# A change to a kernel

A Trainium2 kernel in Tile for eight cores. Each change is traced through the code before it is run; then its result is given, and at the end why.

## The inputs

From the reference program:

~~~python
kernel_name = 'mk_xattn_ffn_d1_seqx_r8_776fa1'
_drawn_inputs = setup_float32
def setup_float32(seed: int=0):
    np.random.seed(seed)
    _w = jnp.asarray
    def _rec_inputs():
        import jax
        import jax.numpy as jnp
        _rk = jax.random.key(0)
        x = 7.22e-05 + 1 * jax.random.normal(jax.random.fold_in(_rk, 1), (16, 128, 256), jnp.float32)
        _lenS = 128 - jax.random.randint(jax.random.fold_in(_rk, 7), (16,), 0, max(1, 128 // 4) + 1, jnp.int32)
        _lenS2 = 128 - jax.random.randint(jax.random.fold_in(_rk, 8), (16,), 0, max(1, 128 // 4) + 1, jnp.int32)
        _ctx_512P = jax.random.normal(jax.random.fold_in(_rk, 11), (16, 16, 64), jnp.float32)
        _ctx_512c = jax.random.dirichlet(jax.random.fold_in(_rk, 511), 0.3 * jnp.ones((16,), jnp.float32), (16, 128))
        _ctx_512t = jnp.einsum('bsk,bkd->bsd', _ctx_512c, _ctx_512P)
        _ctx_512t = _ctx_512t * jax.lax.rsqrt(jnp.mean(jnp.square(_ctx_512t)) + 1e-12) * 0.953939
        ctx_512 = -0.000514642 + 1.00011 * (_ctx_512t + 0.3 * jax.random.normal(jax.random.fold_in(_rk, 611), (16, 128, 64), jnp.float32))
        return (x, ctx_512)
    x, ctx_512 = _rec_inputs()
    def _L0_xattn_setup():
        import jax, jax.numpy as jnp
        import numpy as np
        import math
        NUM_Q_HEADS = 32
        NUM_KV_HEADS = 8
        key = jax.random.key(0)
        k1, k2, k3 = jax.random.split(key, 3)
        B, S, E = (2, 256, 256)
        kv_E = NUM_KV_HEADS * (E // NUM_Q_HEADS)
        q = jax.random.normal(k1, (B, S, E), dtype=jnp.float32)
        k = jax.random.normal(k2, (B, S, kv_E), dtype=jnp.float32)
        v = jax.random.normal(k3, (B, S, kv_E), dtype=jnp.float32)
        return {'q': q, 'k': k, 'v': v}
    _L0_xattn_all = _L0_xattn_setup()
    _L0_xattn_in = {k: v for k, v in _L0_xattn_all.items() if k in ()}
    del _L0_xattn_all
    def _L0_ffn_setup():
        import jax, jax.numpy as jnp
        import numpy as np
        NUM_ACT = 2
        key = jax.random.key(0)
        k1, k2, k3, k4, k5 = jax.random.split(key, 5)
        B, S, D, I, E = (4, 64, 256, 512, 8)
        x = jax.random.normal(k1, (B, S, D), dtype=jnp.float32)
        gate_w = jax.random.normal(k2, (E, D), dtype=jnp.float32) * 0.02
        w1 = jax.random.normal(k3, (E, I, D), dtype=jnp.float32) * 0.02
        w2 = jax.random.normal(k4, (E, D, I), dtype=jnp.float32) * 0.02
        w3 = jax.random.normal(k5, (E, I, D), dtype=jnp.float32) * 0.02
        return {'x': x, 'gate_w': gate_w, 'w1': w1, 'w2': w2, 'w3': w3}
    _L0_ffn_all = _L0_ffn_setup()
    _L0_ffn_in = {k: v for k, v in _L0_ffn_all.items() if k in ('gate_w', 'w1', 'w2', 'w3')}
    del _L0_ffn_all
    return {'x': x, 'ctx_512': ctx_512, 'L0_ffn_gate_w': _L0_ffn_in['gate_w'], 'L0_ffn_w1': _L0_ffn_in['w1'], 'L0_ffn_w2': _L0_ffn_in['w2'], 'L0_ffn_w3': _L0_ffn_in['w3']}
def setup_float32(seed=0):
    import zlib
    import numpy as np
    out = dict(_drawn_inputs(seed))
    spreads = {}
    factors = {'L0_ffn_gate_w': 5.254, 'L0_ffn_w1': 4.615, 'L0_ffn_w2': 4.568, 'L0_ffn_w3': 4.567}
    for name, (base, spread) in spreads.items():
        noise = np.random.default_rng([zlib.crc32(name.encode()), seed]).standard_normal(out[name].shape)
        drawn = base * np.exp(spread * noise) if base else spread * noise
        out[name] = jnp.asarray(drawn.astype(out[name].dtype))
    for name, factor in factors.items():
        out[name] = (out[name] * factor).astype(out[name].dtype)
    return out
def setup_inputs():
    return {k: jnp.asarray(v).astype(jnp.bfloat16) for k, v in setup_float32(0).items()}
~~~

## The kernel

This version passes the check below.

~~~python
import numpy as np
import ml_dtypes
from concourse import bass, mybir
AF = mybir.ActivationFunctionType
OP = mybir.AluOpType
AX = mybir.AxisListType
F32 = mybir.dt.float32
BF = mybir.dt.bfloat16
R8 = ("core_a", "core_b", "hbm")
def input_shard_spec():
    return {
        "x": (R8, None, None),
        "ctx_512": (R8, None, None),
        "L0_ffn_w1": (R8, None, None),
        "L0_ffn_w2": (R8, None, None),
        "L0_ffn_w3": (R8, None, None),
    }
def kernel(tc, ins, outs):
    nc = tc.nc
    x, ctx, gate = ins["x"], ins["ctx_512"], ins["L0_ffn_gate_w"]
    w1, w2, w3 = ins["L0_ffn_w1"], ins["L0_ffn_w2"], ins["L0_ffn_w3"]
    out = outs[0]
    V, A, T, G = nc.vector, nc.scalar, nc.tensor, nc.gpsimd
    idf = np.eye(128, dtype=np.float32)
    gm = np.zeros((128, 4), np.float32)
    for p in range(128):
        gm[p, (p // 8) % 4] = 1.0
    cbf_d = nc.inline_tensor(idf.astype(ml_dtypes.bfloat16), name="c_idb")
    cf_d = nc.inline_tensor(np.concatenate([idf, gm], 1).copy(), name="c_idf")
    from contextlib import ExitStack
    es = ExitStack()
    with es:
        sb = es.enter_context(tc.tile_pool(name="sb", bufs=1))
        wk = es.enter_context(tc.tile_pool(name="wk", bufs=2))
        xs = sb.tile([128, 2, 256], BF, name="xs")
        nc.sync.dma_start(out=xs[:], in_=x.rearrange("b p d -> p b d"))
        cs = sb.tile([128, 2, 64], BF, name="cs")
        nc.scalar.dma_start(out=cs[:], in_=ctx.rearrange("b p d -> p b d"))
        idb = sb.tile([128, 128], BF, name="idb")
        nc.sync.dma_start(out=idb[:], in_=cbf_d[:])
        cf = sb.tile([128, 132], F32, name="cf")
        nc.scalar.dma_start(out=cf[:], in_=cf_d[:])
        w1n = sb.tile([128, 4, 256], BF, name="w1n")
        w3n = sb.tile([128, 4, 256], BF, name="w3n")
        w2n = sb.tile([128, 2, 512], BF, name="w2n")
        nc.gpsimd.dma_start(out=w1n[:], in_=w1.rearrange("e (c p) d -> p (e c) d", p=128))
        nc.gpsimd.dma_start(out=w3n[:], in_=w3.rearrange("e (c p) d -> p (e c) d", p=128))
        nc.gpsimd.dma_start(out=w2n[:], in_=w2.rearrange("e (c p) i -> p (e c) i", p=128))
        gw = sb.tile([8, 256], BF, name="gw")
        nc.sync.dma_start(out=gw[:], in_=gate[:, :])
        ident = idb[:]
        identf = cf[:, 0:128]
        wmine = sb.tile([128, 3072], BF, name="wmine")
        wall = sb.tile([128, 8, 3072], BF, name="wall")
        qT = sb.tile([128, 2, 2, 128], BF, name="qT")
        kpad = sb.tile([128, 4, 2, 2, 128], BF, name="kpad")
        va = sb.tile([128, 2, 8, 9], BF, name="va")
        gT = sb.tile([128, 2, 8], F32, name="gT")
        x1 = sb.tile([128, 2, 256], F32, name="x1")
        xT = sb.tile([128, 2, 2, 128], BF, name="xT")
        xT32 = sb.tile([128, 2, 2, 128], F32, name="xT32")
        gatew = sb.tile([128, 2, 8], F32, name="gatew")
        def rstd_of(mv, n):
            r = wk.tile([128, 2], F32, name="rstd")
            A.activation(r[:, 0:n], mv, AF.Ln, bias=epst[:], scale=1.0)
            A.activation(r[:, 0:n], r[:, 0:n], AF.Exp, scale=-0.5)
            return r
        epst = sb.tile([128, 1], F32, name="epst")
        V.memset(epst[:], 1e-5)
        with tc.tile_pool(name="ps_tr", bufs=2, space=bass.MemoryType.PSUM) as ptr, \
             tc.tile_pool(name="ps_sc", bufs=2, space=bass.MemoryType.PSUM) as psc, \
             tc.tile_pool(name="ps_av", bufs=2, space=bass.MemoryType.PSUM) as pav:
            kd = sb.tile([128, 2, 8, 4, 8], BF, name="kd")
            csr = cs[:].rearrange("p b (k d) -> p b k d", d=8)
            for s in range(4):
                G.tensor_copy(kd[:, :, :, s, :], csr)
            V.memset(va[:], 1.0)
            V.tensor_copy(va[:, :, :, 0:8], csr)
            kps = ptr.tile([128, 2, 2, 128], BF, name="tr")
            for b in range(2):
                for hf in range(2):
                    T.transpose(kps[:, hf, b, :], kd[:, b, hf * 4:(hf + 1) * 4, :, :].rearrange("p k s d -> p (k s d)"), ident)
            for g in range(4):
                if g % 2:
                    V.tensor_scalar(kpad[:, g], kps[:], cf[:, 128 + g:129 + g], None, OP.mult)
                else:
                    A.activation(kpad[:, g], kps[:], AF.Copy, scale=cf[:, 128 + g:129 + g])
            mv = wk.tile([128, 2, 2], F32, name="mv")
            for b in range(2):
                st = wk.tile([128, 6], F32, name="st")
                V.bn_stats(st[:], xs[:, b, :])
                V.bn_aggr(mv[:, b, :], st[:])
            rs1 = rstd_of(mv[:, :, 1], 2)
            qps = ptr.tile([128, 2, 2, 128], BF, name="tr")
            for b in range(2):
                q = wk.tile([128, 256], BF, name="q")
                V.tensor_scalar(q[:], xs[:, b, :], mv[:, b, 0:1], rs1[:, b:b + 1], OP.subtract, OP.mult)
                for hf in range(2):
                    T.transpose(qps[:, hf, b, :], q[:, hf * 128:(hf + 1) * 128], ident)
            V.tensor_copy(qT[:], qps[:])
            wv = wmine[:]
            for wi, wn in ((0, w1n), (1, w3n)):
                for k in range(2):
                    tp = ptr.tile([128, 512], BF, name="tr")
                    for c in range(4):
                        T.transpose(tp[:, c * 128:(c + 1) * 128], wn[:, c, k * 128:(k + 1) * 128], ident)
                    V.tensor_copy(wv[:, wi * 1024 + k * 512: wi * 1024 + (k + 1) * 512], tp[:])
            for c2 in range(2):
                tp = ptr.tile([128, 2, 256], BF, name="tr")
                for c in range(2):
                    for k in range(2):
                        T.transpose(tp[:, c, k * 128:(k + 1) * 128], w2n[:, k, (c2 * 2 + c) * 128:(c2 * 2 + c + 1) * 128], ident)
                V.tensor_copy(wv[:, 2048 + c2 * 512: 2048 + (c2 + 1) * 512], tp[:])
            gps = ptr.tile([128, 2, 8], BF, name="tr")
            for k in range(2):
                T.transpose(gps[:, k, :], gw[:, k * 128:(k + 1) * 128], ident[0:8, 0:8])
            V.tensor_copy(gT[:], gps[:])
            with tc.collective(replica_groups=[list(range(8))], shared_outs=[wall[:]], sems=1) as cc:
                (recv,) = cc.sems
                inc = cc.remote_dma_broadcast_einops(wall[:], wmine[:], remote_sem=recv, repeat="R p f -> S p R f")
                cc.wait_inc(recv, inc, acquire=[wall[:]])
            for b in range(2):
                ops = pav.tile([128, 32, 9], F32, name="ops")
                for hf in range(2):
                    for rp in range(2):
                        sc = psc.tile([128, 2, 512], F32, name="sc")
                        for g in range(4):
                            for rr in range(2):
                                r = rp * 2 + rr
                                T.matmul(sc[:, rr, g * 128:(g + 1) * 128],
                                         kpad[32 * r:32 * r + 32, g, hf, b, :],
                                         qT[32 * r:32 * r + 32, hf, b, :],
                                         start=True, stop=True, tile_position=(32 * r, 0))
                        pT = wk.tile([128, 2, 512], BF, name="pT")
                        A.activation(pT[:], sc[:], AF.Exp, scale=float(1.0 / np.sqrt(8.0)))
                        for rr in range(2):
                            kh = hf * 4 + rp * 2 + rr
                            for g in range(4):
                                T.matmul(ops[:, kh * 4 + g, :], pT[:, rr, g * 128:(g + 1) * 128], va[:, b, kh, :], start=True, stop=True)
                rs = wk.tile([128, 32], F32, name="rs")
                V.reciprocal(rs[:], ops[:, :, 8])
                o = wk.tile([128, 32, 8], F32, name="o")
                V.tensor_tensor(o[:], ops[:, :, 0:8], rs[:].unsqueeze(2).to_broadcast([128, 32, 8]), OP.mult)
                V.tensor_tensor(x1[:, b, :], o[:].rearrange("p h d -> p (h d)"), xs[:, b, :], OP.add)
                mv2 = wk.tile([128, 2], F32, name="mv2")
                st2 = wk.tile([128, 6], F32, name="st2")
                V.bn_stats(st2[:], x1[:, b, :])
                V.bn_aggr(mv2[:], st2[:])
                r2 = rstd_of(mv2[:, 1:2], 1)
                xn = wk.tile([128, 256], F32, name="xn")
                V.tensor_scalar(xn[:], x1[:, b, :], mv2[:, 0:1], r2[:, 0:1], OP.subtract, OP.mult)
                xps = ptr.tile([128, 2, 128], F32, name="tr")
                for k in range(2):
                    T.transpose(xps[:, k, :], xn[:, k * 128:(k + 1) * 128], identf)
                V.tensor_copy(xT32[:, :, b, :], xps[:])
                A.copy(xT[:, :, b, :], xps[:])
                lg = ptr.tile([128, 8], F32, name="tr")
                for k in range(2):
                    T.matmul(lg[:], xT32[:, k, b, :], gT[:, k, :], start=(k == 0), stop=(k == 1))
                m8 = wk.tile([128, 8], F32, name="m8")
                V.max(m8[:], lg[:])
                nm = wk.tile([128, 1], F32, name="nm")
                V.tensor_scalar(nm[:], m8[:, 0:1], -1.0, None, OP.mult)
                ex = wk.tile([128, 8], F32, name="ex")
                A.activation(ex[:], lg[:], AF.Exp, bias=nm[:])
                mk = wk.tile([128, 8], F32, name="mk")
                V.tensor_scalar(mk[:], lg[:], m8[:, 1:2], None, OP.is_ge)
                gu = wk.tile([128, 8], F32, name="gu")
                V.tensor_tensor(gu[:], mk[:], ex[:], OP.mult)
                den = wk.tile([128, 1], F32, name="den")
                V.reduce_sum(den[:], gu[:], axis=AX.X)
                V.reciprocal(den[:], den[:])
                V.tensor_scalar(gatew[:, b, :], gu[:], den[:], None, OP.mult)
        acc = sb.tile([128, 2, 256], F32, name="acc")
        ob = sb.tile([128, 2, 256], BF, name="ob")
        with tc.tile_pool(name="ps_h", bufs=3, space=bass.MemoryType.PSUM) as ph, \
             tc.tile_pool(name="ps_y", bufs=2, space=bass.MemoryType.PSUM) as py:
            for e in range(8):
                we = wall[:, e, :]
                hT = wk.tile([128, 4, 256], BF, name="hT")
                for i2 in range(2):
                    h1 = ph.tile([128, 2, 256], F32, name="h1")
                    h3 = ph.tile([128, 2, 256], F32, name="h3")
                    for j in range(2):
                        i = i2 * 2 + j
                        for hh, base in ((h1, 0), (h3, 1024)):
                            for k in range(2):
                                T.matmul(hh[:, j, :], we[:, base + k * 512 + i * 128: base + k * 512 + (i + 1) * 128],
                                         xT[:, k].rearrange("p b t -> p (b t)"), start=(k == 0), stop=(k == 1))
                    s1 = wk.tile([128, 2, 256], BF, name="s1")
                    A.activation(s1[:], h1[:], AF.Silu)
                    V.tensor_tensor(hT[:, i2 * 2:i2 * 2 + 2, :], h3[:], s1[:], OP.mult)
                yp = py.tile([128, 2, 256], F32, name="yp")
                for b in range(2):
                    for i in range(4):
                        T.matmul(yp[:, b, :], hT[:, i, b * 128:(b + 1) * 128], we[:, 2048 + i * 256: 2048 + (i + 1) * 256],
                                 start=(i == 0), stop=(i == 3))
                for b in range(2):
                    V.scalar_tensor_tensor(acc[:, b, :] if e < 7 else ob[:, b, :], yp[:, b, :], gatew[:, b, e:e + 1],
                                           (x1 if e == 0 else acc)[:, b, :], OP.mult, OP.add)
        every = sb.tile([128, 8, 512], BF, name="every")
        with tc.collective(replica_groups=[list(range(8))], shared_outs=[every[:]], sems=1) as cc:
            (recv,) = cc.sems
            inc = cc.remote_dma_broadcast_einops(every[:], ob[:].rearrange("p b d -> p (b d)"), remote_sem=recv, repeat="R p f -> S p R f")
            cc.wait_inc(recv, inc, acquire=[every[:]])
        nc.sync.dma_start(out=out.rearrange("(r b) p d -> p r b d", b=2), in_=every[:].rearrange("p r (b d) -> p r b d", b=2))
~~~

## The check

Each version is built for the chip and then run in the instruction-level simulator with its race detector on. The run must end, and the outputs must be finite and agree with the reference within bounds. A version can fail by a data race, a semaphore race, a deadlock, NaN or inf, wrong values, a read of memory that it has not written, or a refusal by the build. The simulator fills memory that was never written with NaN and refuses most reads of bytes that still belong to an earlier tile. Tile gives a tile its slot at its first write; tiles of one tag take their slots in the order in which the code first writes them, while other ready work may be reordered; a deadlock over slots is found when the kernel is built.

## Change 1, to the kernel above

~~~diff
--- before.py
+++ after.py
@@ -5,8 +5,13 @@
 OP = mybir.AluOpType
 AX = mybir.AxisListType
 F32 = mybir.dt.float32
+F16 = mybir.dt.float16
+I32 = mybir.dt.int32
 BF = mybir.dt.bfloat16
+PSUM = bass.MemoryType.PSUM
 R8 = ("core_a", "core_b", "hbm")
+SCALE = float(1.0 / np.sqrt(8.0))
+K2MAX = 198.0
 def input_shard_spec():
     return {
         "x": (R8, None, None),
@@ -15,110 +20,273 @@
         "L0_ffn_w2": (R8, None, None),
         "L0_ffn_w3": (R8, None, None),
     }
+def slow_path(tc, S):
+    nc = tc.nc
+    V, A, T, G = nc.vector, nc.scalar, nc.tensor, nc.gpsimd
+    xs, cs, idb, idf, gT, wall, ob = S["xs"], S["cs"], S["idb"], S["idf"], S["gT"], S["wall"], S["ob"]
+    with tc.tile_pool(name="sl", bufs=1) as sl, tc.tile_pool(name="sps", bufs=1, space=PSUM) as sp:
+        q = sl.tile([128, 2, 256], F32, name="sq")
+        kf = sl.tile([128, 2, 64], F32, name="skf")
+        o = sl.tile([128, 2, 256], F32, name="so")
+        mv = sl.tile([128, 2, 2], F32, name="smv")
+        st = sl.tile([128, 6], F32, name="sst")
+        r = sl.tile([128, 2], F32, name="sr")
+        x1 = sl.tile([128, 2, 256], F32, name="sx1")
+        xT = sl.tile([128, 2, 2, 128], BF, name="sxT")
+        xT32 = sl.tile([128, 2, 2, 128], F32, name="sxT32")
+        gt = sl.tile([128, 2, 8], F32, name="sgt")
+        def ln(dst, src):
+            for b in range(2):
+                V.bn_stats(st[:], src[:, b, :])
+                V.bn_aggr(mv[:, b, :], st[:])
+            G.tensor_scalar(r[:], mv[:, :, 1], 1e-5, -0.5, OP.add, OP.pow)
+            for b in range(2):
+                V.tensor_scalar(dst[:, b, :], src[:, b, :], mv[:, b, 0:1], r[:, b:b + 1], OP.subtract, OP.mult)
+        ln(q, xs)
+        V.tensor_copy(kf[:], cs[:])
+        qt = sl.tile([8, 5, 128], F32, name="sqt")
+        mx = sl.tile([128, 4], F32, name="smx")
+        pe = sl.tile([128, 4, 128], F32, name="spe")
+        pt = sl.tile([128, 4, 128], F32, name="spt")
+        sm = sl.tile([128, 4], F32, name="ssm")
+        xk = sl.tile([128, 40], F32, name="sxk")
+        ov = sl.tile([128, 32], F32, name="sov")
+        ps5 = sp.tile([8, 4, 128], F32, name="sps5")
+        ps6 = sp.tile([8, 128], F32, name="sps6")
+        pss = sp.tile([128, 4, 128], F32, name="spss")
+        pso = sp.tile([128, 4, 8], F32, name="spso")
+        for b in range(2):
+            with tc.For_i(0, 8, 1) as kh:
+                V.tensor_copy(xk[:, 0:32], q[:, b, bass.ds(kh * 32, 32)])
+                V.tensor_copy(xk[:, 32:40], kf[:, b, bass.ds(kh * 8, 8)])
+                for g in range(4):
+                    T.transpose(ps5[:, g, :], xk[:, g * 8:g * 8 + 8], idf)
+                T.transpose(ps6[:], xk[:, 32:40], idf)
+                V.tensor_copy(qt[:, 0:4, :], ps5[:])
+                V.tensor_copy(qt[:, 4, :], ps6[:])
+                for g in range(4):
+                    T.matmul(pss[:, g, :], qt[:, g, :], qt[:, 4, :], start=True, stop=True)
+                V.reduce_max(mx[:], pss[:], axis=AX.X)
+                V.tensor_tensor(pe[:], pss[:], mx[:].unsqueeze(2).to_broadcast([128, 4, 128]), OP.subtract)
+                A.activation(pe[:], pe[:], AF.Exp, scale=SCALE)
+                V.reduce_sum(sm[:], pe[:], axis=AX.X)
+                V.reciprocal(sm[:], sm[:])
+                for g in range(4):
+                    T.transpose(pss[:, g, :], pe[:, g, :], idf)
+                V.tensor_copy(pt[:], pss[:])
+                for g in range(4):
+                    T.matmul(pso[:, g, :], pt[:, g, :], xk[:, 32:40], start=True, stop=True)
+                V.tensor_tensor(ov[:].rearrange("p (g d) -> p g d", d=8), pso[:],
+                                sm[:].unsqueeze(2).to_broadcast([128, 4, 8]), OP.mult)
+                V.tensor_copy(o[:, b, bass.ds(kh * 32, 32)], ov[:])
+        V.tensor_tensor(x1[:], o[:], xs[:], OP.add)
+        ln(q, x1)
+        tp = sp.tile([128, 2, 128], F32, name="stp")
+        lg = sp.tile([128, 8], F32, name="slg")
+        m8 = sl.tile([128, 8], F32, name="sm8")
+        ex = sl.tile([128, 8], F32, name="sex")
+        dn = sl.tile([128, 1], F32, name="sdn")
+        for b in range(2):
+            for k in range(2):
+                T.transpose(tp[:, k, :], q[:, b, k * 128:(k + 1) * 128], idf)
+            V.tensor_copy(xT32[:, :, b, :], tp[:])
+            V.tensor_copy(xT[:, :, b, :], tp[:])
+            for k in range(2):
+                T.matmul(lg[:], xT32[:, k, b, :], gT[:, k, :], start=(k == 0), stop=(k == 1))
+            V.max(m8[:], lg[:])
+            V.tensor_scalar(ex[:], lg[:], m8[:, 0:1], None, OP.subtract)
+            A.activation(ex[:], ex[:], AF.Exp)
+            V.scalar_tensor_tensor(gt[:, b, :], lg[:], m8[:, 1:2], ex[:], OP.is_ge, OP.mult)
+            V.reduce_sum(dn[:], gt[:, b, :], axis=AX.X)
+            V.reciprocal(dn[:], dn[:])
+            V.tensor_scalar(gt[:, b, :], gt[:, b, :], dn[:], None, OP.mult)
+        we = sl.tile([128, 4, 768], BF, name="swe")
+        ge = sl.tile([128, 2], F32, name="sge")
+        s1 = sl.tile([128, 256], BF, name="ss1")
+        hT = sl.tile([128, 4, 256], BF, name="shT")
+        h13 = sp.tile([128, 2, 256], F32, name="sh13")
+        yp = sp.tile([128, 2, 256], F32, name="syp")
+        with tc.For_i(0, 8, 1) as e:
+            for c in range(4):
+                V.tensor_copy(we[:, c, :], wall[c][:, bass.ds(e, 1), :].rearrange("p o f -> p (o f)"))
+            V.tensor_copy(ge[:], gt[:, :, bass.ds(e, 1)].rearrange("p b o -> p (b o)"))
+            for c in range(4):
+                for j in range(2):
+                    for k in range(2):
+                        T.matmul(h13[:, j, :], we[:, c, (j * 2 + k) * 128:(j * 2 + k + 1) * 128],
+                                 xT[:, k].rearrange("p b t -> p (b t)"), start=(k == 0), stop=(k == 1))
+                A.activation(s1[:], h13[:, 0, :], AF.Silu)
+                V.tensor_tensor(hT[:, c, :], h13[:, 1, :], s1[:], OP.mult)
+            for b in range(2):
+                for c in range(4):
+                    T.matmul(yp[:, b, :], hT[:, c, b * 128:(b + 1) * 128], we[:, c, 512:768], start=(c == 0), stop=(c == 3))
+                V.scalar_tensor_tensor(x1[:, b, :], yp[:, b, :], ge[:, b:b + 1], x1[:, b, :], OP.mult, OP.add)
+        V.tensor_copy(ob[:], x1[:])
 def kernel(tc, ins, outs):
     nc = tc.nc
     x, ctx, gate = ins["x"], ins["ctx_512"], ins["L0_ffn_gate_w"]
     w1, w2, w3 = ins["L0_ffn_w1"], ins["L0_ffn_w2"], ins["L0_ffn_w3"]
     out = outs[0]
     V, A, T, G = nc.vector, nc.scalar, nc.tensor, nc.gpsimd
-    idf = np.eye(128, dtype=np.float32)
+    eye = np.eye(128, dtype=np.float32)
+    up = np.triu(np.ones((128, 128), np.float32))
+    one = np.ones((128, 128), np.float32)
+    iot = np.tile(np.arange(1, 129, dtype=np.float32)[None], (128, 1))
     gm = np.zeros((128, 4), np.float32)
     for p in range(128):
         gm[p, (p // 8) % 4] = 1.0
-    cbf_d = nc.inline_tensor(idf.astype(ml_dtypes.bfloat16), name="c_idb")
-    cf_d = nc.inline_tensor(np.concatenate([idf, gm], 1).copy(), name="c_idf")
-    from contextlib import ExitStack
-    es = ExitStack()
-    with es:
-        sb = es.enter_context(tc.tile_pool(name="sb", bufs=1))
-        wk = es.enter_context(tc.tile_pool(name="wk", bufs=2))
+    ch_d = nc.inline_tensor(eye.astype(np.float16), name="c_idh")
+    cb_d = nc.inline_tensor(np.concatenate([eye, up, one, iot], 1).astype(ml_dtypes.bfloat16), name="c_b")
+    cf_d = nc.inline_tensor(np.concatenate([eye, gm], 1).copy(), name="c_f")
+    with tc.tile_pool(name="sb", bufs=1) as sb, tc.tile_pool(name="wk", bufs=2) as wk:
         xs = sb.tile([128, 2, 256], BF, name="xs")
         nc.sync.dma_start(out=xs[:], in_=x.rearrange("b p d -> p b d"))
         cs = sb.tile([128, 2, 64], BF, name="cs")
         nc.scalar.dma_start(out=cs[:], in_=ctx.rearrange("b p d -> p b d"))
-        idb = sb.tile([128, 128], BF, name="idb")
-        nc.sync.dma_start(out=idb[:], in_=cbf_d[:])
+        idh = sb.tile([128, 128], F16, name="idh")
+        nc.sync.dma_start(out=idh[:], in_=ch_d[:])
         cf = sb.tile([128, 132], F32, name="cf")
         nc.scalar.dma_start(out=cf[:], in_=cf_d[:])
+        cb = sb.tile([128, 512], BF, name="cb")
+        nc.sync.dma_start(out=cb[:], in_=cb_d[:])
         w1n = sb.tile([128, 4, 256], BF, name="w1n")
         w3n = sb.tile([128, 4, 256], BF, name="w3n")
         w2n = sb.tile([128, 2, 512], BF, name="w2n")
-        nc.gpsimd.dma_start(out=w1n[:], in_=w1.rearrange("e (c p) d -> p (e c) d", p=128))
-        nc.gpsimd.dma_start(out=w3n[:], in_=w3.rearrange("e (c p) d -> p (e c) d", p=128))
-        nc.gpsimd.dma_start(out=w2n[:], in_=w2.rearrange("e (c p) i -> p (e c) i", p=128))
+        nc.scalar.dma_start(out=w1n[:], in_=w1.rearrange("e (c p) d -> p (e c) d", p=128))
+        nc.sync.dma_start(out=w3n[:], in_=w3.rearrange("e (c p) d -> p (e c) d", p=128))
+        nc.sync.dma_start(out=w2n[:], in_=w2.rearrange("e (c p) i -> p (e c) i", p=128))
         gw = sb.tile([8, 256], BF, name="gw")
         nc.sync.dma_start(out=gw[:], in_=gate[:, :])
-        ident = idb[:]
-        identf = cf[:, 0:128]
-        wmine = sb.tile([128, 3072], BF, name="wmine")
-        wall = sb.tile([128, 8, 3072], BF, name="wall")
-        qT = sb.tile([128, 2, 2, 128], BF, name="qT")
-        kpad = sb.tile([128, 4, 2, 2, 128], BF, name="kpad")
+        idb, upt, ones, iota = cb[:, 0:128], cb[:, 128:256], cb[:, 256:384], cb[:, 384:512]
+        idf = cf[:, 0:128]
+        wmine = [sb.tile([128, 768], BF, name=f"wmine{c}") for c in range(4)]
+        wall = [sb.tile([128, 8, 768], BF, name=f"wall{c}") for c in range(4)]
+        qT = sb.tile([128, 2, 2, 128], F16, name="qT")
+        kpad = sb.tile([128, 4, 2, 2, 128], F16, name="kpad")
         va = sb.tile([128, 2, 8, 9], BF, name="va")
         gT = sb.tile([128, 2, 8], F32, name="gT")
         x1 = sb.tile([128, 2, 256], F32, name="x1")
-        xT = sb.tile([128, 2, 2, 128], BF, name="xT")
-        xT32 = sb.tile([128, 2, 2, 128], F32, name="xT32")
-        gatew = sb.tile([128, 2, 8], F32, name="gatew")
-        def rstd_of(mv, n):
-            r = wk.tile([128, 2], F32, name="rstd")
-            A.activation(r[:, 0:n], mv, AF.Ln, bias=epst[:], scale=1.0)
-            A.activation(r[:, 0:n], r[:, 0:n], AF.Exp, scale=-0.5)
-            return r
-        epst = sb.tile([128, 1], F32, name="epst")
-        V.memset(epst[:], 1e-5)
-        with tc.tile_pool(name="ps_tr", bufs=2, space=bass.MemoryType.PSUM) as ptr, \
-             tc.tile_pool(name="ps_sc", bufs=2, space=bass.MemoryType.PSUM) as psc, \
-             tc.tile_pool(name="ps_av", bufs=2, space=bass.MemoryType.PSUM) as pav:
-            kd = sb.tile([128, 2, 8, 4, 8], BF, name="kd")
+        xn = sb.tile([128, 2, 256], BF, name="xn")
+        mk = sb.tile([128, 2, 8], BF, name="mk")
+        gb = sb.tile([128, 2, 8], BF, name="gb")
+        P = sb.tile([128, 2, 8, 128], BF, name="P")
+        ST = sb.tile([128, 2, 8, 128], BF, name="ST")
+        xg = sb.tile([128, 2, 1024], BF, name="xg")
+        gsl = sb.tile([128, 8], F32, name="gsl")
+        ob = sb.tile([128, 2, 256], BF, name="ob")
+        flag = sb.tile([1, 1], I32, name="flag")
+        def prep_w(c, ptr, ev):
+            tp = ptr.tile([128, 768], BF, name="tr")
+            for wi, wn in ((0, w1n), (1, w3n)):
+                for k in range(2):
+                    T.transpose(tp[:, (wi * 2 + k) * 128:(wi * 2 + k + 1) * 128], wn[:, c, k * 128:(k + 1) * 128], idb)
+            for k in range(2):
+                T.transpose(tp[:, 512 + k * 128:640 + k * 128], w2n[:, k, c * 128:(c + 1) * 128], idb)
+            V.tensor_copy(wmine[c][:], tp[:])
+        with tc.tile_pool(name="ps_tr", bufs=2, space=PSUM) as ptr, \
+             tc.tile_pool(name="ps_sc", bufs=2, space=PSUM) as psc, \
+             tc.tile_pool(name="ps_av", bufs=2, space=PSUM) as pav, \
+             tc.collective(replica_groups=[list(range(8))], shared_outs=[w[:] for w in wall], sems=4) as cc:
+            def send_w(c):
+                inc = cc.remote_dma_broadcast_einops(wall[c][:], wmine[c][:], remote_sem=cc.sems[c], repeat="R p f -> S p R f")
+                return inc
+            nc.scalar.preload_act_table(AF.Exp)
+            mv = wk.tile([128, 2, 2], F32, name="mv")
+            for b in range(2):
+                st = wk.tile([128, 6], F32, name="st")
+                V.bn_stats(st[:], xs[:, b, :])
+                V.bn_aggr(mv[:, b, :], st[:])
+            rs1 = wk.tile([128, 2], F32, name="rs1")
+            G.tensor_scalar(rs1[:], mv[:, :, 1], 1e-5, -0.5, OP.add, OP.pow)
+            kd = sb.tile([128, 2, 8, 4, 8], F16, name="kd")
             csr = cs[:].rearrange("p b (k d) -> p b k d", d=8)
-            for s in range(4):
-                G.tensor_copy(kd[:, :, :, s, :], csr)
-            V.memset(va[:], 1.0)
-            V.tensor_copy(va[:, :, :, 0:8], csr)
-            kps = ptr.tile([128, 2, 2, 128], BF, name="tr")
+            for b in range(2):
+                V.tensor_copy(kd[:, b], csr[:, b].unsqueeze(2).to_broadcast([128, 8, 4, 8]))
+            kps = ptr.tile([128, 2, 2, 128], F16, name="tr")
             for b in range(2):
                 for hf in range(2):
-                    T.transpose(kps[:, hf, b, :], kd[:, b, hf * 4:(hf + 1) * 4, :, :].rearrange("p k s d -> p (k s d)"), ident)
+                    T.transpose(kps[:, hf, b, :], kd[:, b, hf * 4:(hf + 1) * 4, :, :].rearrange("p k s d -> p (k s d)"), idh[:])
             for g in range(4):
                 if g % 2:
                     V.tensor_scalar(kpad[:, g], kps[:], cf[:, 128 + g:129 + g], None, OP.mult)
                 else:
                     A.activation(kpad[:, g], kps[:], AF.Copy, scale=cf[:, 128 + g:129 + g])
-            mv = wk.tile([128, 2, 2], F32, name="mv")
-            for b in range(2):
-                st = wk.tile([128, 6], F32, name="st")
-                V.bn_stats(st[:], xs[:, b, :])
-                V.bn_aggr(mv[:, b, :], st[:])
-            rs1 = rstd_of(mv[:, :, 1], 2)
-            qps = ptr.tile([128, 2, 2, 128], BF, name="tr")
-            for b in range(2):
-                q = wk.tile([128, 256], BF, name="q")
+            qps = ptr.tile([128, 2, 2, 128], F16, name="tr")
+            for b in range(2):
+                q = wk.tile([128, 256], F16, name="q")
                 V.tensor_scalar(q[:], xs[:, b, :], mv[:, b, 0:1], rs1[:, b:b + 1], OP.subtract, OP.mult)
                 for hf in range(2):
-                    T.transpose(qps[:, hf, b, :], q[:, hf * 128:(hf + 1) * 128], ident)
-            V.tensor_copy(qT[:], qps[:])
-            wv = wmine[:]
-            for wi, wn in ((0, w1n), (1, w3n)):
-                for k in range(2):
-                    tp = ptr.tile([128, 512], BF, name="tr")
-                    for c in range(4):
-                        T.transpose(tp[:, c * 128:(c + 1) * 128], wn[:, c, k * 128:(k + 1) * 128], ident)
-                    V.tensor_copy(wv[:, wi * 1024 + k * 512: wi * 1024 + (k + 1) * 512], tp[:])
-            for c2 in range(2):
-                tp = ptr.tile([128, 2, 256], BF, name="tr")
-                for c in range(2):
-                    for k in range(2):
-                        T.transpose(tp[:, c, k * 128:(k + 1) * 128], w2n[:, k, (c2 * 2 + c) * 128:(c2 * 2 + c + 1) * 128], ident)
-                V.tensor_copy(wv[:, 2048 + c2 * 512: 2048 + (c2 + 1) * 512], tp[:])
-            gps = ptr.tile([128, 2, 8], BF, name="tr")
-            for k in range(2):
-                T.transpose(gps[:, k, :], gw[:, k * 128:(k + 1) * 128], ident[0:8, 0:8])
-            V.tensor_copy(gT[:], gps[:])
-            with tc.collective(replica_groups=[list(range(8))], shared_outs=[wall[:]], sems=1) as cc:
-                (recv,) = cc.sems
-                inc = cc.remote_dma_broadcast_einops(wall[:], wmine[:], remote_sem=recv, repeat="R p f -> S p R f")
-                cc.wait_inc(recv, inc, acquire=[wall[:]])
+                    T.transpose(qps[:, hf, b, :], q[:, hf * 128:(hf + 1) * 128], idh[:])
+                V.tensor_copy(qT[:, :, b, :], qps[:, :, b, :])
+            G.memset(va[:], 1.0)
+            G.tensor_copy(va[:, :, :, 0:8], csr)
+            prep_w(0, ptr, 0)
+            inc = send_w(0)
+            gmn = wk.tile([8, 1], F32, name="gmn")
+            gwc = wk.tile([8, 256], F32, name="gwc")
+            ks = wk.tile([128, 128], F32, name="ks")
+            kr = wk.tile([128, 16], F32, name="kr")
+            km = sb.tile([128, 1], F32, name="km")
+            kmx = sb.tile([1, 1], F32, name="kmx")
+            def side():
+                V.reduce_sum(gmn[:], gw[:], axis=AX.X)
+                V.tensor_scalar(gmn[:], gmn[:], 1.0 / 256, None, OP.mult)
+                V.tensor_scalar(gwc[:], gw[:], gmn[:], None, OP.subtract)
+                gps = ptr.tile([128, 2, 8], F32, name="tr")
+                for k in range(2):
+                    T.transpose(gps[:, k, :], gwc[:, k * 128:(k + 1) * 128], idf[0:8, 0:8])
+                V.tensor_copy(gT[:], gps[:])
+                G.tensor_tensor(ks[:], cs[:].rearrange("p b f -> p (b f)"), cs[:].rearrange("p b f -> p (b f)"), OP.mult)
+                V.reduce_sum(kr[:], ks[:].rearrange("p (k d) -> p k d", d=8), axis=AX.X)
+                V.reduce_max(km[:], kr[:], axis=AX.X)
+                kp = ptr.tile([1, 128], F32, name="tr")
+                T.transpose(kp[:], km[:], idf)
+                V.reduce_max(kmx[:], kp[:], axis=AX.X)
+            def post(b, ops):
+                rs = wk.tile([128, 32], F32, name="rs")
+                V.reciprocal(rs[:], ops[:, :, 8])
+                o = wk.tile([128, 32, 8], F32, name="o")
+                V.tensor_tensor(o[:], ops[:, :, 0:8], rs[:].unsqueeze(2).to_broadcast([128, 32, 8]), OP.mult)
+                V.tensor_tensor(x1[:, b, :], o[:].rearrange("p h d -> p (h d)"), xs[:, b, :], OP.add)
+                xps = ptr.tile([128, 2, 128], F32, name="tr")
+                for k in range(2):
+                    T.transpose(xps[:, k, :], x1[:, b, k * 128:(k + 1) * 128], idf)
+                xT = wk.tile([128, 2, 128], F32, name="xT")
+                if b:
+                    A.copy(xT[:], xps[:])
+                else:
+                    V.tensor_copy(xT[:], xps[:])
+                mv2 = wk.tile([128, 2], F32, name="mv2")
+                st2 = wk.tile([128, 6], F32, name="st2")
+                V.bn_stats(st2[:], x1[:, b, :])
+                V.bn_aggr(mv2[:], st2[:])
+                r2 = wk.tile([128, 1], F32, name="r2")
+                G.tensor_scalar(r2[:], mv2[:, 1:2], 1e-5, -0.5, OP.add, OP.pow)
+                lg = ptr.tile([128, 8], F32, name="tr")
+                for k in range(2):
+                    T.matmul(lg[:], xT[:, k, :], gT[:, k, :], start=(k == 0), stop=(k == 1))
+                m8 = wk.tile([128, 8], F32, name="m8")
+                V.max(m8[:], lg[:])
+                V.tensor_scalar(mk[:, b, :], lg[:], m8[:, 1:2], None, OP.is_ge)
+                cps = ptr.tile([128, 8], F32, name="tr")
+                if b:
+                    T.matmul(cps[:], ones, mk[:, 0, :], start=True, stop=False)
+                T.matmul(cps[:], upt, mk[:, b, :], start=(b == 0), stop=True)
+                pos = wk.tile([128, 8], F32, name="pos")
+                V.tensor_tensor(pos[:], cps[:], mk[:, b, :], OP.mult)
+                for e in range(8):
+                    V.tensor_scalar(P[:, b, e, :], iota, pos[:, e:e + 1], None, OP.is_equal)
+                G.tensor_scalar(xn[:, b, :], x1[:, b, :], mv2[:, 0:1], r2[:], OP.subtract, OP.mult)
+                nb = wk.tile([128, 1], F32, name="nb")
+                V.scalar_tensor_tensor(nb[:], m8[:, 0:1], -1.0, r2[:], OP.mult, OP.mult)
+                ex = wk.tile([128, 8], F32, name="ex")
+                A.activation(ex[:], lg[:], AF.Exp, bias=nb[:], scale=r2[:])
+                gu = wk.tile([128, 8], F32, name="gu")
+                V.tensor_tensor(gu[:], ex[:], mk[:, b, :], OP.mult)
+                den = wk.tile([128, 1], F32, name="den")
+                V.reduce_sum(den[:], gu[:], axis=AX.X)
+                V.reciprocal(den[:], den[:])
+                V.tensor_scalar(gb[:, b, :], gu[:], den[:], None, OP.mult)
             for b in range(2):
                 ops = pav.tile([128, 32, 9], F32, name="ops")
                 for hf in range(2):
@@ -132,72 +300,91 @@
                                          qT[32 * r:32 * r + 32, hf, b, :],
                                          start=True, stop=True, tile_position=(32 * r, 0))
                         pT = wk.tile([128, 2, 512], BF, name="pT")
-                        A.activation(pT[:], sc[:], AF.Exp, scale=float(1.0 / np.sqrt(8.0)))
+                        A.activation(pT[:], sc[:], AF.Exp, scale=SCALE)
                         for rr in range(2):
                             kh = hf * 4 + rp * 2 + rr
                             for g in range(4):
                                 T.matmul(ops[:, kh * 4 + g, :], pT[:, rr, g * 128:(g + 1) * 128], va[:, b, kh, :], start=True, stop=True)
-                rs = wk.tile([128, 32], F32, name="rs")
-                V.reciprocal(rs[:], ops[:, :, 8])
-                o = wk.tile([128, 32, 8], F32, name="o")
-                V.tensor_tensor(o[:], ops[:, :, 0:8], rs[:].unsqueeze(2).to_broadcast([128, 32, 8]), OP.mult)
-                V.tensor_tensor(x1[:, b, :], o[:].rearrange("p h d -> p (h d)"), xs[:, b, :], OP.add)
-                mv2 = wk.tile([128, 2], F32, name="mv2")
-                st2 = wk.tile([128, 6], F32, name="st2")
-                V.bn_stats(st2[:], x1[:, b, :])
-                V.bn_aggr(mv2[:], st2[:])
-                r2 = rstd_of(mv2[:, 1:2], 1)
-                xn = wk.tile([128, 256], F32, name="xn")
-                V.tensor_scalar(xn[:], x1[:, b, :], mv2[:, 0:1], r2[:, 0:1], OP.subtract, OP.mult)
-                xps = ptr.tile([128, 2, 128], F32, name="tr")
-                for k in range(2):
-                    T.transpose(xps[:, k, :], xn[:, k * 128:(k + 1) * 128], identf)
-                V.tensor_copy(xT32[:, :, b, :], xps[:])
-                A.copy(xT[:, :, b, :], xps[:])
-                lg = ptr.tile([128, 8], F32, name="tr")
-                for k in range(2):
-                    T.matmul(lg[:], xT32[:, k, b, :], gT[:, k, :], start=(k == 0), stop=(k == 1))
-                m8 = wk.tile([128, 8], F32, name="m8")
-                V.max(m8[:], lg[:])
-                nm = wk.tile([128, 1], F32, name="nm")
-                V.tensor_scalar(nm[:], m8[:, 0:1], -1.0, None, OP.mult)
-                ex = wk.tile([128, 8], F32, name="ex")
-                A.activation(ex[:], lg[:], AF.Exp, bias=nm[:])
-                mk = wk.tile([128, 8], F32, name="mk")
-                V.tensor_scalar(mk[:], lg[:], m8[:, 1:2], None, OP.is_ge)
-                gu = wk.tile([128, 8], F32, name="gu")
-                V.tensor_tensor(gu[:], mk[:], ex[:], OP.mult)
-                den = wk.tile([128, 1], F32, name="den")
-                V.reduce_sum(den[:], gu[:], axis=AX.X)
-                V.reciprocal(den[:], den[:])
-                V.tensor_scalar(gatew[:, b, :], gu[:], den[:], None, OP.mult)
-        acc = sb.tile([128, 2, 256], F32, name="acc")
-        ob = sb.tile([128, 2, 256], BF, name="ob")
-        with tc.tile_pool(name="ps_h", bufs=3, space=bass.MemoryType.PSUM) as ph, \
-             tc.tile_pool(name="ps_y", bufs=2, space=bass.MemoryType.PSUM) as py:
+                        if b == 0 and (hf, rp) != (1, 1):
+                            prep_w(1 + hf * 2 + rp, ptr, 0)
+                            send_w(1 + hf * 2 + rp)
+                        if b == 0 and hf and rp:
+                            side()
+                post(b, ops)
+            for c in range(4):
+                cc.wait_inc(cc.sems[c], inc, acquire=[wall[c][:]])
+        with tc.tile_pool(name="ps_h", bufs=4, space=PSUM) as ph, \
+             tc.tile_pool(name="ps_y", bufs=1, space=PSUM) as py:
+            ypt = [py.tile([128, 2, 256], F32, name=f"y{i}") for i in range(4)]
+            for hf in range(2):
+                for k in range(2):
+                    gx = ph.tile([128, 512], F32, name="h")
+                    for b in range(2):
+                        T.matmul(gx[:], xn[:, b, k * 128:(k + 1) * 128],
+                                 P[:, b, hf * 4:(hf + 1) * 4, :].rearrange("p e s -> p (e s)"), start=(b == 0), stop=(b == 1))
+                    if k:
+                        V.tensor_copy(xg[:, k, hf * 512:(hf + 1) * 512], gx[:])
+                    else:
+                        A.copy(xg[:, k, hf * 512:(hf + 1) * 512], gx[:])
+            nc.scalar.preload_act_table(AF.Silu)
+            def up_unit(c, hf):
+                h1 = ph.tile([128, 4, 128], F32, name="h")
+                h3 = ph.tile([128, 4, 128], F32, name="h")
+                for j in range(4):
+                    e = hf * 4 + j
+                    for hh, o0 in ((h1, 0), (h3, 256)):
+                        for k in range(2):
+                            T.matmul(hh[:, j, :], wall[c][:, e, o0 + k * 128:o0 + (k + 1) * 128],
+                                     xg[:, k, e * 128:(e + 1) * 128], start=(k == 0), stop=(k == 1))
+                s1 = wk.tile([128, 4, 128], BF, name="s1")
+                A.activation(s1[:], h1[:], AF.Silu)
+                hT = wk.tile([128, 4, 128], BF, name="hT")
+                V.tensor_tensor(hT[:], h3[:], s1[:], OP.mult)
+                return c, hf, hT
+            def down_unit(c, hf, hT):
+                for j in range(4):
+                    e = hf * 4 + j
+                    T.matmul(ypt[e // 2][:, e % 2, :], hT[:, j, :], wall[c][:, e, 512:768], start=(c == 0), stop=(c == 3))
+            prev = None
+            for c in range(4):
+                for hf in range(2):
+                    cur = up_unit(c, hf)
+                    if prev:
+                        down_unit(*prev)
+                    prev = cur
+                if c == 0:
+                    for b in range(2):
+                        tp = ph.tile([128, 8, 128], BF, name="h")
+                        for e in range(8):
+                            T.transpose(tp[:, e, :], P[:, b, e, :], idb)
+                        V.tensor_copy(ST[:, b], tp[:])
+                    gsp = ph.tile([128, 8], F32, name="h")
+                    for e in range(8):
+                        for b in range(2):
+                            T.matmul(gsp[:, e:e + 1], P[:, b, e, :], gb[:, b, e:e + 1], start=(b == 0), stop=(b == 1))
+                    V.tensor_copy(gsl[:], gsp[:])
+                    cnt = ph.tile([128, 8], F32, name="h")
+                    for b in range(2):
+                        T.matmul(cnt[:], ones, mk[:, b, :], start=(b == 0), stop=(b == 1))
+                    cm = wk.tile([1, 1], F32, name="cm")
+                    V.reduce_max(cm[:], cnt[0:1, :], axis=AX.X)
+                    V.tensor_scalar(cm[:], cm[:], 128.5, None, OP.is_gt)
+                    V.scalar_tensor_tensor(flag[:], kmx[:], K2MAX, cm[:], OP.is_gt, OP.add)
+            down_unit(*prev)
+            slow = nc.values_load(flag[:], min_val=0, max_val=2)
+            ysb = sb.tile([128, 8, 256], BF, name="ysb")
             for e in range(8):
-                we = wall[:, e, :]
-                hT = wk.tile([128, 4, 256], BF, name="hT")
-                for i2 in range(2):
-                    h1 = ph.tile([128, 2, 256], F32, name="h1")
-                    h3 = ph.tile([128, 2, 256], F32, name="h3")
-                    for j in range(2):
-                        i = i2 * 2 + j
-                        for hh, base in ((h1, 0), (h3, 1024)):
-                            for k in range(2):
-                                T.matmul(hh[:, j, :], we[:, base + k * 512 + i * 128: base + k * 512 + (i + 1) * 128],
-                                         xT[:, k].rearrange("p b t -> p (b t)"), start=(k == 0), stop=(k == 1))
-                    s1 = wk.tile([128, 2, 256], BF, name="s1")
-                    A.activation(s1[:], h1[:], AF.Silu)
-                    V.tensor_tensor(hT[:, i2 * 2:i2 * 2 + 2, :], h3[:], s1[:], OP.mult)
-                yp = py.tile([128, 2, 256], F32, name="yp")
-                for b in range(2):
-                    for i in range(4):
-                        T.matmul(yp[:, b, :], hT[:, i, b * 128:(b + 1) * 128], we[:, 2048 + i * 256: 2048 + (i + 1) * 256],
-                                 start=(i == 0), stop=(i == 3))
-                for b in range(2):
-                    V.scalar_tensor_tensor(acc[:, b, :] if e < 7 else ob[:, b, :], yp[:, b, :], gatew[:, b, e:e + 1],
-                                           (x1 if e == 0 else acc)[:, b, :], OP.mult, OP.add)
+                if e % 2:
+                    V.tensor_scalar(ysb[:, e, :], ypt[e // 2][:, e % 2, :], gsl[:, e:e + 1], None, OP.mult)
+                else:
+                    A.activation(ysb[:, e, :], ypt[e // 2][:, e % 2, :], AF.Copy, scale=gsl[:, e:e + 1])
+            for b in range(2):
+                fin = ph.tile([128, 256], F32, name="h")
+                for e in range(8):
+                    T.matmul(fin[:], ST[:, b, e, :], ysb[:, e, :], start=(e == 0), stop=(e == 7))
+                V.tensor_tensor(ob[:, b, :], fin[:], x1[:, b, :], OP.add)
+        with tc.If(slow != 0):
+            slow_path(tc, dict(xs=xs, cs=cs, idb=idb, idf=idf, gT=gT, wall=wall, ob=ob))
         every = sb.tile([128, 8, 512], BF, name="every")
         with tc.collective(replica_groups=[list(range(8))], shared_outs=[every[:]], sems=1) as cc:
             (recv,) = cc.sems
~~~

### Trace

1. The diff, in order.
 - Header: adds F16, I32, PSUM, SCALE and K2MAX.
 - `slow_path`: a fallback in its own pools `sl` and `sps`.
 - Constants: `cb` holds identity, `up`, ones and iota in BF; `idh` is an F16 identity.
 - Weight loads move to the scalar and sync queues. `wmine` and `wall` become four chunks of 768 columns.
 - The weight collective opens early, with four semaphores, one per chunk.
 - q and k become F16. LayerNorm uses `G.tensor_scalar(... OP.add, OP.pow)`.
 - `side()` makes `gT` and `kmx`; `post()` makes `mk`, `P`, `xn` and `gb`.
 - The FFN gathers tokens into 128 slots per expert. It uses PSUM tag `h` (4 buffers) and four accumulators `y0`..`y3`, then scatters through `ST`.
 - `flag` selects the slow path under `tc.If`.

2. PSUM space. First scope: `tr` 2 banks, `sc` 2 × 4096 B = 4 banks, `ops` 2 banks at 1152 B padded, which is 8. Second scope: `h` 4, `y0`..`y3` 4, again 8. Slow path: `sps5`, `sps6`, `spss`, `spso`, `stp`, `slg`, `sh13`, `syp` make 8, and the earlier pools are closed by then. The largest `tr` tile is 768 × 2 = 1536 B; the largest `h` is 2048 B. All fit.

3. Do the `tr` slots deadlock? In `post`, `xps` is released by the copy into `xT`. `lg` is held until `mk`, `m8` and `ex` have read it. `cps` takes the slot that `xps` leaves and is released by `pos`. `ex` needs only `nb`, which needs `m8` and `r2`, none behind a later `tr` tile. In `side`, `gps` ends at the `gT` copy and `kp` at `kmx`. No cycle forms.

4. Do the `h` slots deadlock? `up_unit(0,0)` takes two and `up_unit(0,1)` two more; each pair is released by Silu and the product. `tp`, `gsp` and `cnt` are each evacuated at once. `hT` has two buffers: the previous unit's and the current one's, and `down_unit(*prev)` is emitted before the third is written. Closed by that order.

5. Semaphores. `send_w(0)` raises `cc.sems[0]`; the others are sent after the first three attention groups, with c = 1 + hf*2 + rp = 1, 2, 3. The loop `cc.wait_inc(cc.sems[c], inc, acquire=[wall[c][:]])` waits once on each. All four chunks are sent by the same call in `send_w`, so the `inc` saved from chunk 0 fits all four. Each chunk has its own semaphore, so no increment from another send can meet the wait.

6. First writers. `gT` is written in `side()` during b = 0, before `post(0)`. `kmx` is written there and read by `flag`. `P`, `mk`, `gb` and `xn` are filled for both b before the FFN. `xg` is written over all 1024 columns for k = 0, 1. `ysb` gets all eight experts. No read precedes its writer.

7. Engine legality. `G` touches only SBUF, among it `mv`, `kd`'s source `cs`, `va`, `ks`, `xn`. Transposes write their input dtype: F16 into `kps` and `qps`, BF into the weight tile and `tp`, F32 into `gps`, `kp` and `xps`. Pointer scalars are F32. `sc` keeps its two row tiles in separate banks, rr = 0 and 1.

8. Routing arithmetic. Centred gate rows make x1·`gwc` equal to the centred logit; `ex` then applies `r2` and `nb` = −m8·r2. `pos` runs from 1, unselected tokens have 0, and iota is 1..128, exact in BF. For b = 1, `ones` adds the first block's count. An expert above 128 tokens raises the flag; the mean load is 256·2/8 = 64. K2MAX is far above an eight-element squared norm of roughly unit values. The fast result is therefore expected to stand.

9. Accumulation groups that finish in place: `h1`/`h3` run k = 0, 1 consecutively per j; `gx`, `gsp`, `cnt` and `fin` do likewise. A later start in the same bank clears only the bits of a finished group, and the data stays. Those are safe.

10. The down projection is different: `T.matmul(ypt[e // 2][:, e % 2, :], ..., start=(c == 0), stop=(c == 3))`. Each `ypt` tile is [128, 2, 256] F32, 2 × 256 × 4 = 2048 B, exactly one bank, and it holds two experts whose groups span all four c. Do both groups stay open together? The emission order is c = 0 hf = 0 (e 0..3), c = 0 hf = 1 (e 4..7), then c = 1 hf = 0, and so on to c = 3.

11. Bank of `y0` by hand.
 - c = 0, e = 0: start set; bits cleared over the bank, columns 0–255 written, bits set there.
 - c = 0, e = 1: start set again; columns 256–511 written. The Trainium skill's PSUM page states that a first matmul clears the written-bits of the whole 2 KiB bank on the quadrants written, not only of its own columns. The output has 128 partitions, so all four quadrants lose the bits of columns 0–255; data remains.
 - c = 1, e = 0: start False, bit clear, so the product overwrites the c = 0 partial and sets the bits.
 - c = 1, e = 1: bits set, adds.
 - c = 2 and c = 3: both add. No start occurs after c = 0.
 Columns 0–255 end as chunks 1+2+3; columns 256–511 as 0+1+2+3.

12. Can another line rescue it? No memset clears `ypt`, and no matmul restores the bits between the e = 1 start and c = 1. The same pattern holds for (2,3), (4,5), (6,7): experts 0, 2, 4, 6 lose chunk 0, 128 of 512 hidden units. Were the pair reordered, the other member would lose it.

13. Size of the error. Weights have deviation near 0.09, inputs near 1, so h1 and h3 are near 1.5 and an expert's output is near 3. Dropping a quarter of the hidden sum leaves an error near half that deviation, weighted by the gate, on most tokens (all whose top two include an even expert). This is far beyond BF rounding, yet finite: the lost values are overwritten by valid products.

14. Weighing. Slots, semaphores, writers and operands show no earlier stop. The lost chunk is certain on every schedule, by the PSUM page raises no error on a chip, and reaches `ob` through `ysb` and `fin`. The forecast is a completed run with finite but wrong outputs.

Verdict before the run: it gives wrong values (chance of passing: 8 in 100).

### Result

The version was refused by the build.

~~~text
AssertionError: tensor_scalar on nc.gpsimd: op0=add and op1=pow must each be one of bypass, add, subtract, mult, max, min, is_equal, is_gt, is_ge, is_le, is_lt, the Pool engine's TENSOR_SCALAR op set (neuron-cc: NCC_IXCG966 "Instruction engine check failed (Pool)"; a bit-vector op pair is a Vector-engine-only form there, NCC_IBIR766). not_equal and the bit-vector ops run on nc.vector.tensor_scalar; divide, pow, mod and abs_max on neither engine's tensor_scalar
~~~

## Trying a fix

The message refuses a `tensor_scalar` on `nc.gpsimd` with op0=add and op1=pow: pow is outside Pool's set and allowed on neither engine's `tensor_scalar`. The change wrote that pair three times, for `rs1`, for `r2` in `post`, and in `ln` of `slow_path`; which was met first is not stated. Moving to `nc.vector` cannot help. All three need (var + 1e-5)^-0.5, which the earlier kernel made with ScalarE Ln, bias 1e-5, then Exp with scale -0.5. A second fault waits behind the refusal, found in steps 10 to 12: each `ypt` bank holds two groups open over four c, and the second start clears the first group's bits. Zeroing each `ypt` tile and issuing no start gives a right sum whichever bits are set, in any order of the pair.

~~~diff
--- before.py
+++ after.py
@@ -32,4 +32,6 @@
         st = sl.tile([128, 6], F32, name="sst")
         r = sl.tile([128, 2], F32, name="sr")
+        ep = sl.tile([128, 1], F32, name="sep")
+        V.memset(ep[:], 1e-5)
         x1 = sl.tile([128, 2, 256], F32, name="sx1")
         xT = sl.tile([128, 2, 2, 128], BF, name="sxT")
@@ -40,5 +42,6 @@
                 V.bn_stats(st[:], src[:, b, :])
                 V.bn_aggr(mv[:, b, :], st[:])
-            G.tensor_scalar(r[:], mv[:, :, 1], 1e-5, -0.5, OP.add, OP.pow)
+            A.activation(r[:], mv[:, :, 1], AF.Ln, bias=ep[:], scale=1.0)
+            A.activation(r[:], r[:], AF.Exp, scale=-0.5)
             for b in range(2):
                 V.tensor_scalar(dst[:, b, :], src[:, b, :], mv[:, b, 0:1], r[:, b:b + 1], OP.subtract, OP.mult)
@@ -176,4 +179,6 @@
         ob = sb.tile([128, 2, 256], BF, name="ob")
         flag = sb.tile([1, 1], I32, name="flag")
+        epst = sb.tile([128, 1], F32, name="epst")
+        V.memset(epst[:], 1e-5)
         def prep_w(c, ptr, ev):
             tp = ptr.tile([128, 768], BF, name="tr")
@@ -198,5 +203,6 @@
                 V.bn_aggr(mv[:, b, :], st[:])
             rs1 = wk.tile([128, 2], F32, name="rs1")
-            G.tensor_scalar(rs1[:], mv[:, :, 1], 1e-5, -0.5, OP.add, OP.pow)
+            A.activation(rs1[:], mv[:, :, 1], AF.Ln, bias=epst[:], scale=1.0)
+            A.activation(rs1[:], rs1[:], AF.Exp, scale=-0.5)
             kd = sb.tile([128, 2, 8, 4, 8], F16, name="kd")
             csr = cs[:].rearrange("p b (k d) -> p b k d", d=8)
@@ -262,5 +268,6 @@
                 V.bn_aggr(mv2[:], st2[:])
                 r2 = wk.tile([128, 1], F32, name="r2")
-                G.tensor_scalar(r2[:], mv2[:, 1:2], 1e-5, -0.5, OP.add, OP.pow)
+                A.activation(r2[:], mv2[:, 1:2], AF.Ln, bias=epst[:], scale=1.0)
+                A.activation(r2[:], r2[:], AF.Exp, scale=-0.5)
                 lg = ptr.tile([128, 8], F32, name="tr")
                 for k in range(2):
@@ -317,4 +324,6 @@
              tc.tile_pool(name="ps_y", bufs=1, space=PSUM) as py:
             ypt = [py.tile([128, 2, 256], F32, name=f"y{i}") for i in range(4)]
+            for yt in ypt:
+                V.memset(yt[:], 0.0)
             for hf in range(2):
                 for k in range(2):
@@ -345,5 +354,5 @@
                 for j in range(4):
                     e = hf * 4 + j
-                    T.matmul(ypt[e // 2][:, e % 2, :], hT[:, j, :], wall[c][:, e, 512:768], start=(c == 0), stop=(c == 3))
+                    T.matmul(ypt[e // 2][:, e % 2, :], hT[:, j, :], wall[c][:, e, 512:768], start=False, stop=(c == 3))
             prev = None
             for c in range(4):
~~~

No pow is left in the kernel, and Ln followed by Exp ran in the passing version. Each accumulator starts from zero, so a set bit adds to zero and a clear bit overwrites it, and all four chunks remain. PSUM stays at eight banks; the two new constants hold 4 bytes per partition each. The remaining risk is another refusal, likely in the newly built `slow_path` or its dynamic slices, which the first refusal may have hidden. Chance of passing: 66 in 100.

The patched version stopped with an error in the simulator.

~~~text
concourse.bass_interp.WorkerFailure: Worker process crashed during simulation: 1 (exit code 1), 2 (exit code 1), 3 (exit code 1), 4 (exit code 1), 5 (exit code 1), 6 (exit code 1), 7 (exit code 1), 8 (exit code 1)
Worker 1 raised RuntimeError: I-574: start=False matmul into y0_505 outside an open accumulation group in that PSUM bank (none started, already stopped, or the data belongs to another group): missing start=True?
(The other workers' errors are in this exception's `raised`, and on stderr.)
~~~

### A second try, on top of the first

The run shows that the pow cure held, since the build passed; the patch for the second fault fell short. Worker 1 names `y0`: a matmul with start=False met no open group in its bank. The cause is that patch: it gave every matmul in `down_unit` start=False, and the memset of `ypt` by VectorE opens no group. Restoring start=(c == 0) alone would bring back the trace's loss, because two experts share each bank and chunks 1 to 3 come after both starts. A repair needs a start per expert and only one unfinished group per bank. So all eight `hT` are kept and each expert's four matmuls run together afterwards. Chunk 3, whose `hT` is written last, opens the group, so no start is ready early, while an earlier expert still waits for a chunk.

~~~diff
--- before.py
+++ after.py
@@ -324,6 +324,4 @@
              tc.tile_pool(name="ps_y", bufs=1, space=PSUM) as py:
             ypt = [py.tile([128, 2, 256], F32, name=f"y{i}") for i in range(4)]
-            for yt in ypt:
-                V.memset(yt[:], 0.0)
             for hf in range(2):
                 for k in range(2):
@@ -348,18 +346,16 @@
                 s1 = wk.tile([128, 4, 128], BF, name="s1")
                 A.activation(s1[:], h1[:], AF.Silu)
-                hT = wk.tile([128, 4, 128], BF, name="hT")
+                hT = sb.tile([128, 4, 128], BF, name=f"hT{c}{hf}")
                 V.tensor_tensor(hT[:], h3[:], s1[:], OP.mult)
                 return c, hf, hT
-            def down_unit(c, hf, hT):
+            def down_unit(hf, hTs):
                 for j in range(4):
                     e = hf * 4 + j
-                    T.matmul(ypt[e // 2][:, e % 2, :], hT[:, j, :], wall[c][:, e, 512:768], start=False, stop=(c == 3))
-            prev = None
+                    for c in (3, 0, 1, 2):
+                        T.matmul(ypt[e // 2][:, e % 2, :], hTs[c, hf][:, j, :], wall[c][:, e, 512:768], start=(c == 3), stop=(c == 2))
+            hTs = {}
             for c in range(4):
                 for hf in range(2):
-                    cur = up_unit(c, hf)
-                    if prev:
-                        down_unit(*prev)
-                    prev = cur
+                    hTs[c, hf] = up_unit(c, hf)[2]
                 if c == 0:
                     for b in range(2):
@@ -380,5 +376,6 @@
                     V.tensor_scalar(cm[:], cm[:], 128.5, None, OP.is_gt)
                     V.scalar_tensor_tensor(flag[:], kmx[:], K2MAX, cm[:], OP.is_gt, OP.add)
-            down_unit(*prev)
+            for hf in range(2):
+                down_unit(hf, hTs)
             slow = nc.values_load(flag[:], min_val=0, max_val=2)
             ysb = sb.tile([128, 8, 256], BF, name="ysb")
~~~

Each expert's group now opens and closes before its bank neighbour starts, so the start clears only finished bits and every later matmul finds an open group. The eight `hT` tiles of 1024 B come to 8 KiB per partition in place of two, which fits beside the 48 KiB of `wall`, and PSUM is unchanged. The stages after the down projection have not yet been seen to run: the flag load, the scatter and the conditional. That is the main risk left. Chance of passing: 77 in 100.

The patched version passed the check.

The check confirms that the patched version builds, finishes and agrees with the reference; it was not run on a chip. The patch cures both faults. The separate hunks were not tested alone, and no result shows `slow_path` being taken. Given up are Pool's part in the LayerNorm factor and the down products issued between the up units. The first try's zeroed accumulators broke the simulator's group rule; that run shows no wrong sum. The second try's "A repair needs a start per expert" is too strict for trn2: groups in disjoint columns of a bank may also stay open together where only the first matmul issued there has a start, or where the bank is zeroed and no matmul has one. The simulator refused the second form. The two experts of a bank still rely on queue order.

## Why change 1 failed

The deciding rule is the build's own and is read from its message: both ops of a Pool `tensor_scalar` must be in the listed set. Before the change, `rstd_of` protected these lines by working on ScalarE.

The second rule is on the Trainium skill's PSUM page: a start clears the written-bits of the whole bank on the quadrants that it writes, so two groups that share a bank and a quadrant must not be open together if each has its own start. The simulator adds, for matmuls issued as these are, that one without a start must fall inside a group opened by a matmul; a memset opens none. In the earlier kernel each half of `yp` finished its four products before the other began.

On a chip. The build refuses this version, so no program exists and nothing reaches a chip.

The trace in hindsight. Step 7 went wrong. It says "`G` touches only SBUF" and lists `mv`, testing the memory but not the operation; `OP.pow` as op1 was never tested against the engine, though step 1 had quoted it. The printed lines show a new form of op on an engine that the earlier kernel used only for `tensor_copy` and DMA starts. To foresee the refusal takes knowledge of the builder's rule.

The second fault, steps 10 to 13, was not reached by the first run, and no run shown tests the old flags `start=(c == 0)` with their interleaved groups. The bit arithmetic of those steps follows the Trainium skill's PSUM page, and the patched version, where each expert's group closes before its neighbour's start in the code's order, passed. Step 14 put a value fault first without clearing the build. Its statement that operands show no earlier stop rests on the gap in step 7, and its forecast of a completed run is false. Its words "raises no error" are not shown for the simulator either: the first try's message lists "the data belongs to another group" as a ground for stopping, which may also cover the old flags.

To carry over. When a change moves arithmetic to `nc.gpsimd.tensor_scalar`, check both ops against the set that the message lists, `pow` being outside it and refused on `nc.vector.tensor_scalar` too, as well as whether the operands lie in SBUF. When two accumulation groups share a PSUM bank and a quadrant and each has its own start, finish one before the other starts.
